# A change to a kernel

A Trainium2 kernel in Tile for eight cores. Each change is traced through the code before it is run; then its result is given, and at the end why.

## The inputs

From the reference program:

~~~python
kernel_name = 'mk_decoder_postln_d1_seqx_r8_d5aff5'
~~~

The reference program's inputs, by name, type and shape, before any split over the cores:

~~~text
x: bfloat16 [64, 64, 256]
ctx_2048: bfloat16 [64, 64, 256]
mask_1xSxS2_ff0: bfloat16 [1, 64, 64]
L0_attn_qkv: bfloat16 [256, 768]
L0_attn_o_proj: bfloat16 [256, 256]
L0_attn_gamma: bfloat16 [256]
L0_attn_beta: bfloat16 [256]
L0_xattn_Wq: bfloat16 [256, 2048]
L0_xattn_bq: bfloat16 [2048]
L0_xattn_Wk: bfloat16 [256, 512]
L0_xattn_bk: bfloat16 [512]
L0_xattn_Wv: bfloat16 [256, 512]
L0_xattn_bv: bfloat16 [512]
L0_xattn_Wo: bfloat16 [2048, 256]
L0_xattn_qn_w: bfloat16 [128]
L0_xattn_kn_w: bfloat16 [128]
L0_ffn_gate_w: bfloat16 [64, 256]
L0_ffn_gu_w: bfloat16 [64, 128, 256]
L0_ffn_dp_w: bfloat16 [64, 256, 64]
L0_ffn_sh_gate_w: bfloat16 [64, 256]
L0_ffn_sh_up_w: bfloat16 [64, 256]
L0_ffn_sh_down_w: bfloat16 [256, 64]
L0_ffn_sh_gate1_w: bfloat16 [1, 256]
~~~

## The kernel

This version passes the check below.

~~~python
import math
from contextlib import ExitStack
import concourse.bass as bass
from concourse import mybir
from concourse.kernels.custom_comms.mesh import tile_mesh_allgather_device
F32 = mybir.dt.float32
BF = mybir.dt.bfloat16
I32 = mybir.dt.int32
ALU = mybir.AluOpType
AF = mybir.ActivationFunctionType
AX = mybir.AxisListType
GROUPS = [list(range(8))]
SH = ("core_a", "core_b", "hbm")
NT = 4
def input_shard_spec():
    return {
        "x": (SH, None, None),
        "ctx_2048": (SH, None, None),
        "L0_ffn_gu_w": (None, SH, None),
        "L0_ffn_dp_w": (None, SH, None),
    }
def interleave(*gens):
    gens = list(gens)
    while gens:
        for g in list(gens):
            if next(g, "end") == "end":
                gens.remove(g)
def lock(*gens, skew=0):
    live = dict(enumerate(gens))
    step = 0
    while live:
        w = 0
        for t in list(live):
            if step >= t * skew:
                r = next(live[t], "end")
                if r == "end":
                    del live[t]
                else:
                    w += r or 0
        step += 1
        yield w
def chain(*gens):
    for g in gens:
        yield from g
def run(main, *fillers):
    for _ in main:
        for g, n in fillers:
            for _ in range(n):
                next(g, None)
def kernel(tc, ins, outs):
    nc = tc.nc
    out = outs[0]
    V, S, G, T = nc.vector, nc.scalar, nc.gpsimd, nc.tensor
    with ExitStack() as st:
        sb = st.enter_context(tc.sbuf_pool(name="const", bufs=1))
        wk = st.enter_context(tc.sbuf_pool(name="work", bufs=2))
        w4 = st.enter_context(tc.sbuf_pool(name="work4", bufs=4))
        w1 = st.enter_context(tc.sbuf_pool(name="work1", bufs=1))
        wb = st.enter_context(tc.sbuf_pool(name="big", bufs=6))
        wa = st.enter_context(tc.sbuf_pool(name="big2", bufs=2))
        wm = st.enter_context(tc.sbuf_pool(name="mid", bufs=5))
        psT = st.enter_context(tc.psum_pool(name="psT", bufs=1))
        psA = st.enter_context(tc.psum_pool(name="psA", bufs=3))
        psG = st.enter_context(tc.psum_pool(name="psG", bufs=3))
        psO = st.enter_context(tc.psum_pool(name="psO", bufs=1))
        S.preload_act_table_set("natural_log_exp_and_others")
        tpb = psT.tile([128, 2, 512], BF, name="tpb")
        tpn = [0]
        def tp_tile(shape):
            tpn[0] += 1
            n = math.prod(shape[1:])
            ap = tpb[0:shape[0], tpn[0] % 2, 0:n]
            return ap.rearrange("p (a b) -> p a b", a=shape[1]) if len(shape) == 3 else ap
        def load(name, shape, src, eng=None, dt=BF):
            t = sb.tile(shape, dt, name=name)
            (eng or nc.sync).dma_start(out=t[:], in_=src)
            return t
        xf = ins["x"].rearrange("b s h -> (b s) h")
        x_sb = load("x_sb", [128, NT, 256], xf.rearrange("(t p) h -> p t h", p=128))
        rows = sb.tile([6, 128], BF, name="rows")
        S.dma_start(out=rows[0:2, :], in_=ins["L0_attn_gamma"].rearrange("(k p) -> k p", p=128))
        S.dma_start(out=rows[2:4, :], in_=ins["L0_attn_beta"].rearrange("(k p) -> k p", p=128))
        qkv = load("qkv", [128, 2, 768], ins["L0_attn_qkv"].rearrange("(k p) n -> p k n", p=128))
        ctx = load("ctx", [128, NT, 256], ins["ctx_2048"].rearrange("b s h -> (b s) h").rearrange("(t p) h -> p t h", p=128))
        rows2 = sb.tile([4, 128], BF, name="rows2")
        S.dma_start(out=rows2[0:1, :], in_=ins["L0_xattn_qn_w"][:].unsqueeze(0))
        S.dma_start(out=rows2[1:2, :], in_=ins["L0_xattn_kn_w"][:].unsqueeze(0))
        S.dma_start(out=rows2[2:4, :], in_=ins["L0_ffn_sh_gate1_w"].rearrange("o (k p) -> (o k) p", p=128))
        Wk = load("Wk", [128, 2, 512], ins["L0_xattn_Wk"].rearrange("(k p) n -> p k n", p=128))
        brow = sb.tile([128, 3072], BF, name="brow")
        V.memset(brow[:], 0.0)
        G.dma_start(out=brow[0:1, 2048:2560], in_=ins["L0_xattn_bk"][:].unsqueeze(0))
        G.dma_start(out=brow[0:1, 2560:3072], in_=ins["L0_xattn_bv"][:].unsqueeze(0))
        G.dma_start(out=brow[0:1, 0:2048], in_=ins["L0_xattn_bq"][:].unsqueeze(0))
        msk = sb.tile([128, 64], BF, name="msk")
        for i in range(2):
            G.dma_start(out=msk[i * 64:(i + 1) * 64, :], in_=ins["mask_1xSxS2_ff0"][0])
        Wv = load("Wv", [128, 2, 512], ins["L0_xattn_Wv"].rearrange("(k p) n -> p k n", p=128))
        wo1 = load("wo1", [128, 2, 256], ins["L0_attn_o_proj"].rearrange("(k p) n -> p k n", p=128))
        gun = w1.tile([128, 8, 256], BF, name="gun")
        dpn = w1.tile([128, 32, 64], BF, name="dpn")
        gv = ins["L0_ffn_gu_w"].rearrange("e (q j) h -> j e q h", j=2)
        for j in range(2):
            nc.sync.dma_start(out=gun[j * 64:(j + 1) * 64, :, :], in_=gv[j])
        Wq = w1.tile([128, 2, 2048], BF, name="Wq", tag="wqe")
        nc.sync.dma_start(out=Wq[:], in_=ins["L0_xattn_Wq"].rearrange("(k p) n -> p k n", p=128))
        for j in range(2):
            nc.sync.dma_start(out=dpn[j * 64:(j + 1) * 64, :, :], in_=ins["L0_ffn_dp_w"][:, :, :])
        Wo = load("Wo", [128, 16, 256], ins["L0_xattn_Wo"].rearrange("(k p) n -> p k n", p=128))
        gwn = load("gwn", [64, 256], ins["L0_ffn_gate_w"][:, :])
        shn = sb.tile([128, 256], BF, name="shn")
        nc.sync.dma_start(out=shn[0:64, :], in_=ins["L0_ffn_sh_gate_w"][:, :])
        nc.sync.dma_start(out=shn[64:128, :], in_=ins["L0_ffn_sh_up_w"][:, :])
        shd = load("shd", [128, 2, 64], ins["L0_ffn_sh_down_w"].rearrange("(k p) i -> p k i", k=2))
        ident = sb.tile([128, 128], BF, name="ident")
        G.memset(ident[:], 0.0)
        G.affine_select(out=ident[:], in_=ident[:], compare_op=ALU.not_equal, fill=1.0, base=0,
                        pattern=[[-1, 128]], channel_multiplier=1)
        cm = sb.tile([128, 128], F32, name="cm")
        G.memset(cm[:], 0.0)
        G.affine_select(out=cm[:], in_=cm[:], compare_op=ALU.is_ge, fill=-1e30, base=0,
                        pattern=[[-1, 128]], channel_multiplier=1)
        G.affine_select(out=cm[:, 0:64], in_=cm[:, 0:64], compare_op=ALU.is_ge, fill=-1e30, base=63,
                        pattern=[[0, 64]], channel_multiplier=-1)
        ones = sb.tile([128, 1], BF, name="ones")
        V.memset(ones[:], 1.0)
        orow = sb.tile([128, 128], BF, name="orow")
        V.memset(orow[:], 1.0)
        e5 = sb.tile([128, 1], F32, name="e5")
        V.memset(e5[:], 1e-5)
        e6 = sb.tile([128, 1], F32, name="e6")
        V.memset(e6[:], 1e-6)
        mhalf = sb.tile([128, 4], F32, name="mhalf")
        V.memset(mhalf[:], -0.5)
        grp = {"kind": None, "prev": [], "cur": []}
        def act(kind, *a, **kw):
            i = S.activation(*a, **kw).ins
            if kind != grp["kind"]:
                grp["kind"], grp["prev"], grp["cur"] = kind, grp["cur"], []
            grp["cur"].append(i)
            for p in grp["prev"]:
                tc.add_manual_dep(i, p.name, mybir.DependencyInfo(mybir.DependencyClass.NoSync,
                                                                  mybir.DependencyReason.DATA), reason="act table group")
        def rstd_of(dst, var, eps, scale=1.0):
            act("E", dst, var, AF.Ln, bias=eps[:], scale=scale)
            act("E", dst, dst, AF.Exp, scale=-0.5)
        def pow_rstd(x, n, sfx=""):
            rs = w4.tile([128, n], F32, name=f"pw{n}{sfx}")
            G.tensor_tensor(out=rs[:], in0=x, in1=mhalf[:, 0:n], op=ALU.pow)
            return rs
        def ln_stats(y, table=False, sfx=""):
            stt = w4.tile([128, 6], F32, name="bnst" + sfx)
            V.bn_stats(out=stt[:], in_=y)
            mv = w4.tile([128, 2], F32, name="bnmv" + sfx)
            V.bn_aggr(out=mv[:], in_=stt[:])
            if not table:
                V.tensor_scalar(out=mv[:, 1:2], in0=mv[:, 1:2], scalar1=1e-5, scalar2=None, op0=ALU.add)
                return mv, pow_rstd(mv[:, 1:2], 1, sfx)
            rs = w4.tile([128, 1], F32, name="bnrs" + sfx)
            rstd_of(rs[:], mv[:, 1:2], e5)
            return mv, rs
        def ln_apply(eng, dst, y, mv, rs):
            eng.tensor_scalar(out=dst, in0=y, scalar1=mv[:, 0:1], scalar2=rs[:], op0=ALU.subtract, op1=ALU.mult)
        tpp = tp_tile([128, 6])
        T.transpose(tpp[:], rows[:], ident[0:6, 0:6])
        prA = sb.tile([128, 6], F32, name="prA")
        V.tensor_copy(out=prA[:, 0:4], in_=tpp[:, 0:4])
        gam = [prA[:, k:k + 1] for k in range(2)]
        bet = [prA[:, 2 + k:3 + k] for k in range(2)]
        xnT = sb.tile([128, 2, 512], BF, name="xnT")
        x2x = w1.tile([128, NT, 256], BF, name="x2x")
        qk1 = w1.tile([128, 4, 512], BF, name="qk1")
        v1 = sb.tile([128, NT, 256], BF, name="v1")
        def ring(t, kind, shape, dt):
            if t >= 2:
                return psG.tile(shape, dt, name="gu", tag="gu")
            return tp_tile(shape) if kind == "tp" else psA.tile(shape, dt, name=kind, tag=kind)
        def self_pre(t):
            xn = wk.tile([128, 256], BF, name="xn")
            mv, rs = ln_stats(x_sb[:, t, :], t < 2, "f" if t > 1 else "")
            ln_apply(V, xn[:], x_sb[:, t, :], mv, rs)
            G.tensor_tensor(out=x2x[:, t, :], in0=x_sb[:, t, :], in1=x_sb[:, t, :], op=ALU.add)
            yield
            tp = ring(t, "tp", [128, 2, 128], BF)
            for k in range(2):
                T.transpose(tp[:, k, :], xn[:, k * 128:(k + 1) * 128], ident[:])
            for k in range(2):
                V.tensor_scalar(out=xnT[:, k, t * 128:(t + 1) * 128], in0=tp[:, k, :], scalar1=gam[k],
                                scalar2=bet[k], op0=ALU.mult, op1=ALU.add)
            yield
        def self_proj(P):
            cs = slice(P * 256, P * 256 + 256)
            for m in range(2):
                ps = ring(2 * P, "mm", [128, 2, 256], F32)
                for n in range(2):
                    for k in range(2):
                        T.matmul(ps[:, n, :], lhsT=qkv[:, k, (m * 2 + n) * 128:(m * 2 + n + 1) * 128],
                                 rhs=xnT[:, k, cs], start=k == 0, stop=k == 1)
                S.copy(qk1[:, 2 * m:2 * m + 2, cs], ps[:])
            yield
            ps = ring(2 * P, "mm", [128, 2, 256], F32)
            for u in range(2):
                t = P * 2 + u
                for k in range(2):
                    T.matmul(ps[:, u, :], lhsT=xnT[:, k, t * 128:(t + 1) * 128],
                             rhs=qkv[:, k, 512:768], start=k == 0, stop=k == 1)
            S.copy(v1[:, P * 2:P * 2 + 2, :], ps[:])
            yield
        x1f = sb.tile([128, NT, 256], F32, name="x1f")
        x1 = sb.tile([128, NT, 256], BF, name="x1")
        x2 = x1f
        x2T = sb.tile([128, 2, 512], BF, name="x2T")
        WT = sb.tile([128, 512], BF, name="WT")
        sg = sb.tile([128, NT], F32, name="sg")
        def self_tile(t):
            ts = slice(t * 128, (t + 1) * 128)
            sps = ring(t, "mm", [128, 128], F32)
            for k in range(2):
                T.matmul(sps[:], lhsT=qk1[:, k, ts], rhs=qk1[:, 2 + k, ts], start=k == 0, stop=k == 1)
            ssb = wk.tile([128, 128], F32, name="ssb")
            V.scalar_tensor_tensor(out=ssb[:], in0=sps[:], scalar=1.0 / 16, in1=cm[:], op0=ALU.mult, op1=ALU.add)
            mx = w4.tile([128, 1], F32, name="mx1")
            V.tensor_reduce(out=mx[:], in_=ssb[:], axis=AX.X, op=ALU.max, negate=True)
            yield
            p1 = wk.tile([128, 128], BF, name="p1")
            sm = w4.tile([128, 1], F32, name="sm1")
            act("E", p1[:], ssb[:], AF.Exp, bias=mx[:], accum_out=sm[:])
            V.reciprocal(out=sm[:], in_=sm[:])
            tp = ring(t, "tp", [128, 128], BF)
            T.transpose(tp[:], p1[:], ident[:])
            pT = wk.tile([128, 128], BF, name="pT1")
            V.tensor_copy(out=pT[:], in_=tp[:])
            yield
            aps = ring(t, "mm", [128, 2, 128], F32)
            for k in range(2):
                T.matmul(aps[:, k, :], lhsT=v1[:, t, k * 128:(k + 1) * 128], rhs=pT[:], start=True, stop=True)
            aT = wk.tile([128, 2, 128], BF, name="aT1")
            S.copy(aT[:], aps[:])
            yield
            ops = ring(t, "mm", [128, 256], F32)
            for k in range(2):
                T.matmul(ops[:], lhsT=aT[:, k, :], rhs=wo1[:, k, :], start=k == 0, stop=k == 1)
            y = wk.tile([128, 256], F32, name="yf")
            V.scalar_tensor_tensor(out=y[:], in0=ops[:], scalar=sm[:], in1=x2x[:, t, :], op0=ALU.mult, op1=ALU.add)
            mv, rs = ln_stats(y[:], t < 2, "f" if t > 1 else "")
            ln_apply(V, x1[:, t, :], y[:], mv, rs)
            ln_apply(V, x1f[:, t, :], y[:], mv, rs)
            yield
        tpp = tp_tile([128, 4])
        T.transpose(tpp[:], rows2[:], ident[0:4, 0:4])
        prB = sb.tile([128, 4], F32, name="prB")
        V.tensor_copy(out=prB[:], in_=tpp[:])
        wqk = sb.tile([128, 1], F32, name="wqk")
        V.tensor_tensor(out=wqk[:], in0=prB[:, 0:1], in1=prB[:, 1:2], op=ALU.mult)
        guT = sb.tile([128, 8, 2048], BF, name="guT")
        dpT = sb.tile([128, 8, 1024], BF, name="dpT")
        def expert_weights():
            gul = w1.tile([128, 2, 8, 128], BF, name="gul")
            for k in range(2):
                for h in range(2):
                    tp = psO.tile([128, 4, 128], BF, name="mo", tag="mo")
                    for q in range(4):
                        T.transpose(tp[:, q, :], gun[:, h * 4 + q, k * 128:(k + 1) * 128], ident[:])
                    S.copy(gul[:, k, h * 4:h * 4 + 4], tp[:])
                    yield
            tile_mesh_allgather_device(tc, guT[:], gul[:].rearrange("p k q e -> p (k q e)"), "R p f -> S p R f",
                                       replica_groups=GROUPS)
            dpl = w1.tile([128, 32, 32], BF, name="dpl")
            for j in range(2):
                js = slice(j * 64, (j + 1) * 64)
                G.tensor_copy(out=dpl[js], in_=dpn[js].rearrange("p h (q j) -> p j q h", j=2)[:, j])
            tile_mesh_allgather_device(tc, dpT[:], dpl[:].rearrange("p q h -> p (q h)"), "R p f -> S p R f",
                                       replica_groups=GROUPS)
            yield
        guv = guT[:].rearrange("p r (k q e) -> p r k q e", k=2, q=8)
        dpv = dpT[:].rearrange("p r (q h) -> p q r h", q=32)
        ctxT = sb.tile([128, 2, 512], BF, name="ctxT")
        kT = sb.tile([128, 4, 512], BF, name="kT")
        v2 = sb.tile([128, NT, 512], BF, name="v2")
        def kv_tile(t):
            ts = slice(t * 128, (t + 1) * 128)
            tp = psG.tile([128, 2, 128], BF, name="gu", tag="gu")
            for k in range(2):
                T.transpose(tp[:, k, :], ctx[:, t, k * 128:(k + 1) * 128], ident[:])
            V.tensor_copy(out=ctxT[:, :, ts], in_=tp[:])
            yield
            ps = psG.tile([128, 4, 128], F32, name="gu", tag="gu")
            psf = ps[:].rearrange("p k d -> p (k d)")
            T.matmul(psf, lhsT=orow[:], rhs=brow[:, 2048:2560], start=True, stop=False)
            for k in range(2):
                T.matmul(psf, lhsT=ctxT[:, k, ts], rhs=Wk[:, k, :], start=False, stop=k == 1)
            ksq = wk.tile([128, 4, 128], BF, name="ksq")
            S.activation(ksq[:], ps[:], AF.Square)
            kss = w4.tile([128, 4], F32, name="kss")
            V.tensor_reduce(out=kss[:], in_=ksq[:], axis=AX.X, op=ALU.add)
            V.tensor_scalar(out=kss[:], in0=kss[:], scalar1=128e-6, scalar2=None, op0=ALU.add)
            kss = pow_rstd(kss[:], 4)
            kn = wk.tile([128, 4, 128], BF, name="kn")
            V.tensor_tensor(out=kn[:], in0=ps[:], in1=kss[:].unsqueeze(2).to_broadcast([128, 4, 128]), op=ALU.mult)
            yield
            tp = psG.tile([128, 4, 128], BF, name="gu", tag="gu")
            for k in range(4):
                T.transpose(tp[:, k, :], kn[:, k, :], ident[:])
            S.activation(kT[:, :, ts], tp[:], AF.Copy, scale=wqk[:])
            ps = psG.tile([128, 512], F32, name="gu", tag="gu")
            T.matmul(ps[:], lhsT=orow[:], rhs=brow[:, 2560:3072], start=True, stop=False)
            for k in range(2):
                T.matmul(ps[:], lhsT=ctxT[:, k, ts], rhs=Wv[:, k, :], start=False, stop=k == 1)
            S.copy(v2[:, t, :], ps[:])
            yield
        gwT = sb.tile([128, 2, 65], BF, name="gwT")
        shT = sb.tile([128, 2, 128], BF, name="shT")
        sdT = sb.tile([64, 2, 128], BF, name="sdT")
        def small_weights():
            tp = psO.tile([128, 2, 64], BF, name="mo", tag="mo")
            for k in range(2):
                T.transpose(tp[:, k, :], gwn[:, k * 128:(k + 1) * 128], ident[0:64, 0:64])
            V.tensor_copy(out=gwT[:, :, 0:64], in_=tp[:])
            V.tensor_copy(out=gwT[:, :, 64], in_=prB[:, 2:4])
            tp = psO.tile([128, 2, 128], BF, name="mo", tag="mo")
            for k in range(2):
                T.transpose(tp[:, k, :], shn[:, k * 128:(k + 1) * 128], ident[:])
            V.tensor_copy(out=shT[:], in_=tp[:])
            sps = psO.tile([64, 2, 128], BF, name="mo", tag="mo")
            for k in range(2):
                T.transpose(sps[:, k, :], shd[:, k, :], ident[:])
            V.tensor_copy(out=sdT[:], in_=sps[:])
            yield
        def cross_tile(t):
            def early(shape):
                return (psA if t < 2 else psG).tile(shape, F32, name="mm", tag="mm" if t < 2 else "gu")
            tp = tp_tile([128, 2, 128]) if t < 2 else psG.tile([128, 2, 128], BF, name="gu", tag="gu")
            for k in range(2):
                T.transpose(tp[:, k, :], x1[:, t, k * 128:(k + 1) * 128], ident[:])
            x1T = wk.tile([128, 2, 128], BF, name="x1T")
            V.tensor_copy(out=x1T[:], in_=tp[:])
            yield 0.5
            qT = wb.tile([128, 2, 16, 64], BF, name="qT", tag="b")
            sq = wb.tile([128, 2, 16, 64], BF, name="sq", tag="b")
            for g in range(4):
                ps = early([128, 4, 128])
                for h in range(4):
                    hh = slice((g * 4 + h) * 128, (g * 4 + h + 1) * 128)
                    T.matmul(ps[:, h, :], lhsT=brow[:, hh], rhs=orow[:], start=True, stop=False)
                    for k in range(2):
                        T.matmul(ps[:, h, :], lhsT=Wq[:, k, hh], rhs=x1T[:, k, :], start=False, stop=k == 1)
                qs = qT[:, :, g * 4:(g + 1) * 4, :]
                S.copy(qs.rearrange("p b h s -> p h b s"), ps[:].rearrange("p h (b s) -> p h b s", b=2))
                (V if g else G).tensor_tensor(out=sq[:, :, g * 4:(g + 1) * 4, :], in0=qs, in1=qs, op=ALU.mult)
                if g % 2:
                    yield 1.0
            ss = early([128, 8, 2])
            for j in range(8):
                for b in range(2):
                    T.matmul(ss[:, j, b:b + 1], lhsT=sq[:, b, 2 * j:2 * j + 2, :].rearrange("p h s -> p (h s)"),
                             rhs=ones[:], start=True, stop=True)
            rq = w4.tile([128, 16], F32, name="rq")
            rstd_of(rq[:], ss[:].rearrange("p j b -> p (j b)"), e6, 1.0 / 128)
            yield 1.0
            s2 = wb.tile([128, 16, 64], F32, name="s2", tag="b")
            for hf in range(2):
                ps = psA.tile([128, 8, 64], F32, name="mm", tag="mm")
                for jj in range(4):
                    j = hf * 4 + jj
                    for b in range(2):
                        T.matmul(ps[:, jj * 2 + b, :],
                                 lhsT=qT[:, b, 2 * j:2 * j + 2, :].rearrange("p h s -> p (h s)"),
                                 rhs=kT[:, j // 2, t * 128 + b * 64:t * 128 + b * 64 + 64], start=True, stop=True)
                h8 = slice(hf * 8, hf * 8 + 8)
                V.tensor_tensor(out=s2[:, h8, :], in0=ps[:],
                                in1=rq[:, h8].unsqueeze(2).to_broadcast([128, 8, 64]), op=ALU.mult)
                G.tensor_tensor(out=s2[:, h8, :], in0=s2[:, h8, :],
                                in1=msk[:].unsqueeze(1).to_broadcast([128, 8, 64]), op=ALU.add)
                yield 1.0
            mx = w4.tile([128, 16], F32, name="mx2")
            p = wm.tile([128, 16, 64], BF, name="p2", tag="m")
            sm = w4.tile([128, 16], F32, name="sm2")
            pT = wm.tile([128, 8, 128], BF, name="pT2", tag="m")
            for hf in range(2):
                h8 = slice(hf * 8, hf * 8 + 8)
                V.tensor_reduce(out=mx[:, h8], in_=s2[:, h8, :], axis=AX.X, op=ALU.max, negate=t < 2 and hf == 1)
                if t > 1 or hf == 0:
                    V.tensor_tensor(out=s2[:, h8, :], in0=s2[:, h8, :],
                                    in1=mx[:, h8].unsqueeze(2).to_broadcast([128, 8, 64]), op=ALU.subtract)
                yield 1.5
            act("E", p[:, 0:8, :], s2[:, 0:8, :], AF.Exp)
            if t > 1:
                act("E", p[:, 8:16, :], s2[:, 8:16, :], AF.Exp)
            else:
                for i in range(8, 16):
                    act("E", p[:, i, :], s2[:, i, :], AF.Exp, bias=mx[:, i:i + 1])
            yield 0.0
            for hf in range(2):
                h8 = slice(hf * 8, hf * 8 + 8)
                V.tensor_reduce(out=sm[:, h8], in_=p[:, h8, :], axis=AX.X, op=ALU.add)
                V.reciprocal(out=sm[:, h8], in_=sm[:, h8])
                G.tensor_tensor(out=p[:, h8, :], in0=p[:, h8, :],
                                in1=sm[:, h8].unsqueeze(2).to_broadcast([128, 8, 64]), op=ALU.mult)
            yield 1.5
            for hf in range(2):
                tp = tp_tile([128, 4, 128])
                for jj in range(4):
                    j = hf * 4 + jj
                    T.transpose(tp[:, jj, :], p[:, 2 * j:2 * j + 2, :].rearrange("p b e -> p (b e)"), ident[:])
                S.copy(pT[:, hf * 4:hf * 4 + 4, :], tp[:])
            yield 1.0
            aT = wa.tile([128, 16, 128], BF, name="aT2", tag="a")
            for kp in range(2):
                pss = [psA.tile([128, 2, 256], F32, name="mm", tag="mm") for b in range(2)]
                for kk in range(2):
                    kv = kp * 2 + kk
                    for b in range(2):
                        T.matmul(pss[b][:, kk, :], lhsT=v2[b * 64:b * 64 + 64, t, kv * 128:(kv + 1) * 128],
                                 rhs=pT[b * 64:b * 64 + 64, 2 * kv:2 * kv + 2, :].rearrange("p j c -> p (j c)"),
                                 start=True, stop=True)
                for b in range(2):
                    o = aT[:, kp * 8:kp * 8 + 8, b * 64:b * 64 + 64]
                    i = pss[b][:].rearrange("p k (h s) -> p (k h) s", s=64)
                    S.copy(o, i)
            yield 1.0
            ops = psA.tile([128, 256], F32, name="mm", tag="mm")
            for h in range(16):
                T.matmul(ops[:], lhsT=aT[:, h, :], rhs=Wo[:, h, :], start=h == 0, stop=h == 15)
            y = wk.tile([128, 256], F32, name="y")
            V.tensor_tensor(out=y[:], in0=ops[:], in1=x1f[:, t, :], op=ALU.add)
            mv, rs = ln_stats(y[:])
            x2b = wk.tile([128, 256], BF, name="x2b")
            ln_apply(V, x2b[:], y[:], mv, rs)
            ln_apply(V, x2[:, t, :], y[:], mv, rs)
            yield 1.5
            ts = slice(t * 128, (t + 1) * 128)
            tp = tp_tile([128, 2, 128])
            for k in range(2):
                T.transpose(tp[:, k, :], x2b[:, k * 128:(k + 1) * 128], ident[:])
            V.tensor_copy(out=x2T[:, :, ts], in_=tp[:])
            lps = psA.tile([128, 65], F32, name="mm", tag="mm")
            for k in range(2):
                T.matmul(lps[:], lhsT=x2T[:, k, ts], rhs=gwT[:, k, :], start=k == 0, stop=k == 1)
            lg = wk.tile([128, 65], F32, name="lg")
            V.tensor_copy(out=lg[:], in_=lps[:])
            yield 0.5
            m8 = w4.tile([128, 8], F32, name="m8")
            V.max(out=m8[:], in_=lg[:, 0:64])
            zap = wk.tile([128, 64], F32, name="zap")
            V.match_replace(out=zap[:], in_to_replace=m8[:], in_values=lg[:, 0:64], imm_value=-1e30)
            V.tensor_tensor(out=zap[:], in0=zap[:], in1=lg[:, 0:64], op=ALU.not_equal)
            nm = w4.tile([128, 1], F32, name="nm")
            de = wk.tile([128, 64], F32, name="de")
            sgt = sg[:, t:t + 1]
            if t < 2:
                V.tensor_scalar(out=nm[:], in0=m8[:, 0:1], scalar1=-1.0, scalar2=None, op0=ALU.mult)
                act("E", de[:], lg[:, 0:64], AF.Exp, bias=nm[:])
                V.tensor_scalar(out=sgt, in0=lg[:, 64:65], scalar1=-80.0, scalar2=None, op0=ALU.max)
                act("E", sgt, sgt, AF.Exp, scale=-1.0)
                V.tensor_scalar(out=sgt, in0=sgt, scalar1=1.0, scalar2=None, op0=ALU.add)
                V.reciprocal(out=sgt, in_=sgt)
            else:
                V.tensor_scalar(out=nm[:], in0=m8[:, 0:1], scalar1=-0.5, scalar2=None, op0=ALU.mult)
                th = wk.tile([128, 65], F32, name="ee")
                act("S", th[:, 0:64], lg[:, 0:64], AF.Tanh, bias=nm[:], scale=0.5)
                act("S", th[:, 64:65], lg[:, 64:65], AF.Tanh, scale=0.5)
                V.tensor_scalar(out=sgt, in0=th[:, 64:65], scalar1=0.5, scalar2=0.5, op0=ALU.mult, op1=ALU.add)
                V.tensor_scalar(out=de[:], in0=th[:, 0:64], scalar1=-1.0, scalar2=1.0, op0=ALU.mult, op1=ALU.add)
                V.reciprocal(out=de[:], in_=de[:])
                V.scalar_tensor_tensor(out=de[:], in0=th[:, 0:64], scalar=1.0, in1=de[:], op0=ALU.add, op1=ALU.mult)
            V.tensor_tensor(out=de[:], in0=de[:], in1=zap[:], op=ALU.mult)
            s8 = w4.tile([128, 1], F32, name="s8")
            V.tensor_reduce(out=s8[:], in_=de[:], axis=AX.X, op=ALU.add)
            V.reciprocal(out=s8[:], in_=s8[:])
            w = wk.tile([128, 2, 64], BF, name="w")
            V.tensor_scalar(out=w[:], in0=de[:].unsqueeze(1).to_broadcast([128, 2, 64]), scalar1=s8[:],
                            scalar2=None, op0=ALU.mult)
            yield 1.0
            tp = tp_tile([128, 128])
            T.transpose(tp[:], w[:].rearrange("p j e -> p (j e)"), ident[:])
            V.tensor_copy(out=WT[:, ts], in_=tp[:])
            yield 0.5
        outv = out.rearrange("b s h -> (b s) h").rearrange("(r t p) h -> p r t h", r=8, t=NT)
        def moe(t0, nt):
            hs = slice(t0 * 128, (t0 + nt) * 128)
            N = nt * 128
            nq = 2 // nt
            st = {}
            def gu_tile(n, shape=(128, 2, 256)):
                if t0 and n % 5 > 1:
                    return psA.tile(list(shape), F32, name="gu", tag="mm")
                return psG.tile(list(shape), F32, name="gu", tag="gu")
            def shared():
                gus = gu_tile(0, (64, 2, N))
                for g in range(2):
                    for k in range(2):
                        T.matmul(gus[:, g, :], lhsT=shT[:, k, g * 64:(g + 1) * 64], rhs=x2T[:, k, hs],
                                 start=k == 0, stop=k == 1)
                ssl = wk.tile([64, N], BF, name="ssl")
                act("S", ssl[:], gus[:, 0, :], AF.Silu)
                sit = wk.tile([64, N], BF, name="sit")
                V.tensor_tensor(out=sit[:], in0=gus[:, 1, :], in1=ssl[:], op=ALU.mult)
                st["ysh"] = ysh = w1.tile([128, nt, 256], F32, name=f"ysh{t0}")
                ps = gu_tile(1, (128, nt, 256))
                for u in range(nt):
                    T.matmul(ps[:, u, :], lhsT=sit[:, u * 128:(u + 1) * 128], rhs=sdT[:].rearrange("p k h -> p (k h)"),
                             start=True, stop=True)
                for u in range(nt):
                    V.scalar_tensor_tensor(out=ysh[:, u, :], in0=ps[:, u, :], scalar=sg[:, t0 + u:t0 + u + 1],
                                           in1=x2[:, t0 + u, :], op0=ALU.mult, op1=ALU.add)
                yield
            def experts():
                st["ops"] = ops = psO.tile([128, nt, 8, 32], F32, name="mo", tag="mo")
                for n in range(32 // nq):
                    gu = gu_tile(n, (128, 2, nq, N))
                    for j in range(nq):
                        q = n * nq + j
                        for g in range(2):
                            for k in range(2):
                                T.matmul(gu[:, g, j, :], lhsT=guv[:, g * 4 + q // 8, k, q % 8, :], rhs=x2T[:, k, hs],
                                         start=k == 0, stop=k == 1)
                    sl = w4.tile([128, nq, N], BF, name="sl")
                    act("S", sl[:], gu[:, 0], AF.Silu)
                    sw = w4.tile([128, nq, N], BF, name="sw")
                    (V if t0 or n % 4 == 3 else G).tensor_tensor(out=sw[:], in0=sl[:], op=ALU.mult,
                                                            in1=WT[:, hs].unsqueeze(1).to_broadcast([128, nq, N]))
                    it = w4.tile([128, nq, N], BF, name="it")
                    V.tensor_tensor(out=it[:], in0=gu[:, 1], in1=sw[:], op=ALU.mult)
                    for j in range(nq):
                        q = n * nq + j
                        for u in range(nt):
                            T.matmul(ops[:, u], lhsT=it[:, j, u * 128:(u + 1) * 128], rhs=dpv[:, q],
                                     start=q == 0 and u == 0, stop=q == 31, skip_group_check=True)
                    yield
            def end():
                ops, ysh = st["ops"], st["ysh"]
                ob = w1.tile([128, nt, 256], BF, name=f"ob{t0}")
                for u in range(nt):
                    y = wk.tile([128, 256], F32, name="y")
                    V.tensor_tensor(out=y[:], in0=ops[:, u].rearrange("p r h -> p (r h)"), in1=ysh[:, u, :], op=ALU.add)
                    mv, rs = ln_stats(y[:])
                    ln_apply(V, ob[:, u, :], y[:], mv, rs)
                for u in range(nt):
                    every = (wa if t0 < 2 else wb).tile([128, 8, 256], BF, name="every", tag="a" if t0 < 2 else "b")
                    tile_mesh_allgather_device(tc, every[:], ob[:, u, :], "R p f -> S p R f", replica_groups=GROUPS)
                    nc.sync.dma_start(out=outv[:, :, t0 + u, :], in_=every[:])
                yield
            return shared(), experts(), end()
        pairs = [(0, 1), (2, 3)]
        def front(P):
            a, b = pairs[P]
            yield from lock(self_pre(a), self_pre(b))
            yield from self_proj(P)
            yield from lock(self_tile(a), self_tile(b))
        def kvs(P):
            a, b = pairs[P]
            yield from lock(kv_tile(a), kv_tile(b))
        def trace(g, n=None):
            while n is None or n > 0:
                if next(g, "end") == "end":
                    return
                n = n - 1 if n else n
        run(front(0), (kvs(0), 1))
        trace(expert_weights())
        trace(small_weights())
        c0 = lock(cross_tile(0), cross_tile(1), skew=1)
        c1 = lock(cross_tile(2), cross_tile(3), skew=1)
        fill = chain(kvs(1), front(1))
        for _ in range(7):
            next(c0)
            trace(fill, 2)
        trace(fill)
        shA, moA, endA = moe(0, 2)
        shB, moB, endB = moe(2, 1)
        shC, moC, endC = moe(3, 1)
        m0 = chain(shA, moA)
        trace(c0)
        trace(c1, 5)
        for _ in range(3):
            trace(m0, 4)
            trace(c1, 1)
        trace(c1, 2)
        for _ in c1:
            trace(m0, 3)
        trace(m0)
        trace(shB)
        trace(moB, 2)
        trace(endA)
        trace(moB)
        trace(shC)
        trace(moC, 2)
        trace(endB)
        trace(moC)
        trace(endC)
~~~

## The check

Each version is built for the chip and then run in the instruction-level simulator with its race detector on. The run must end, and the outputs must be finite and agree with the reference within bounds. A version can fail by a data race, a semaphore race, a deadlock, NaN or inf, wrong values, a read of memory that it has not written, or a refusal by the build. The simulator fills memory that was never written with NaN and refuses most reads of bytes that still belong to an earlier tile. Tile gives a tile its slot at its first write; tiles of one tag take their slots in the order in which the code first writes them, while other ready work may be reordered; a deadlock over slots is found when the kernel is built.

## Change 1, to the kernel above

~~~diff
--- before.py
+++ after.py
@@ -555,25 +555,27 @@
                 if next(g, "end") == "end":
                     return
                 n = n - 1 if n else n
-        run(front(0), (kvs(0), 1))
-        trace(expert_weights())
-        trace(small_weights())
+        run(front(0), (front(1), 1))
+        fill = chain(kvs(0), kvs(1))
         c0 = lock(cross_tile(0), cross_tile(1), skew=1)
         c1 = lock(cross_tile(2), cross_tile(3), skew=1)
-        fill = chain(kvs(1), front(1))
-        for _ in range(7):
+        for _ in range(6):
             next(c0)
-            trace(fill, 2)
+            trace(fill, 1)
         trace(fill)
+        late = chain(expert_weights(), small_weights())
+        trace(late)
         shA, moA, endA = moe(0, 2)
         shB, moB, endB = moe(2, 1)
         shC, moC, endC = moe(3, 1)
         m0 = chain(shA, moA)
+        trace(c0, 3)
+        trace(c1, 2)
+        trace(c0, 2)
+        trace(c1, 3)
+        trace(c0, 2)
+        trace(c1, 3)
         trace(c0)
-        trace(c1, 5)
-        for _ in range(3):
-            trace(m0, 4)
-            trace(c1, 1)
         trace(c1, 2)
         for _ in c1:
             trace(m0, 3)
~~~

### Trace

1. The diff, in order.
   - `run(front(0), (front(1), 1))` replaces `kvs(0)` as filler with `front(1)`. It touches `xn`, `ssb`, `p1`, `pT1`, `aT1`, `yf` (bufs 2), psA `mm` and psG `gu`.
   - `fill` becomes `chain(kvs(0), kvs(1))`, taken one step after each of six `next(c0)`. It touches `ctxT`, `kT`, `v2`, `gu`.
   - `expert_weights` and `small_weights` move behind the fill. They touch `mo`, `guT`, `dpT`, `gwT`, `shT`, `sdT`.
   - `c0` and `c1` are now interleaved 3/2/2/3/2/3/rest/2. This touches `b`, `m`, `a`, `mm`, `gu`, `tpb`.
   - The three `trace(m0, 4)` calls are gone. No shape, pool or operand is altered.

2. Does `front(1)` finish inside `run`? `lock(self_pre…)` yields 3 times, because the step that ends both generators also yields. `self_proj` yields 2 and `lock(self_tile…)` yields 5. That is 10 for the main and 10 for the filler, one for one. The filler's ninth `next` runs the fourth `self_tile` stage, so `x1` and `x1f` of tiles 2 and 3 are traced before `run` returns.

3. Do four self tiles over two slots deadlock? The code now writes xn0, xn1, xn2, xn3 before any transpose reads xn0.
   - xn2 needs xn0 released. That takes `T.transpose(tp[:, k, :], xn[...])` of tile 0, which writes `tpb` and reads only xn0 and `ident`. It waits on nothing of tiles 2 or 3, and ready work may pass the blocked write.
   - ssb2 waits for the exp of tile 0, which reads ssb0 and `mx1` (4 slots). All of these activations are kind "E", so `grp["prev"]` is empty and adds no edge.
   - pT1 of tile 2 waits for aps0 in psA, whose order is sps0, sps1, aps0, aps1 and so on, all of tiles 0 and 1.
   - aT1 of tile 2 waits for ops0, and `yf` is read within its own stage.
   - Tiles 2 and 3 take PSUM through `if t >= 2: return psG.tile`, and their statistics have the suffix "f". Front 0 therefore never waits on front 1, and there is no cycle.

4. Is `kT` written before its first read?
   - c0 has skew 1. Call 1 gives tile 0 stage 1; call 5 gives tile 0 stage 5 and tile 1 stage 4; call 6 gives stages 6 and 5.
   - The first reader is `rhs=kT[:, j // 2, ...]` in stage 5.
   - Fill steps 1, 2, 3 run kv stages 1, 2, 3 of tiles 0 and 1, so `S.activation(kT[:, :, ts], ...)` and `S.copy(v2[:, t, :], ps[:])` stand after call 3. Fill step 4 is the empty end step.
   - Steps 5 and 6 are stages 1 and 2 of `kvs(1)`, and `trace(fill)` completes it. c1 reaches stage 5 for tile 2 only later. Each reader follows its writer.

5. Do the kv slots hold? `ksq` is read within its stage. `kn` goes from stage 2 to stage 3, two tiles over two slots, and `kvs(1)` starts after `kvs(0)` ends. In `gu` each tile is evacuated in the stage that allocates it. c0 uses psA through `early` with t < 2, so the two streams do not share a PSUM tag.

6. Are the late weights late? `gwT` is first read in stage 14, `rhs=gwT[:, k, :]`. At `trace(late)` c0 has made six calls, so tile 0 is at stage 6. `shT`, `sdT`, `guT`, `dpT` are read only by `moe`, traced later. Each `mo` tile is evacuated by a copy before the next. `prB` is written above. The two weight gathers keep their order and still precede those of `end()`. The body of the gather helper is not printed.

7. The interleaving of c0 and c1.
   - c0 +3: tile 0 stages 7–9, tile 1 stages 6–8.
   - c1 +2: tile 2 stages 1–2, tile 3 stage 1.
   - c0 +2: tile 0 stages 10–11, tile 1 stages 9–10.
   - c1 +3: tile 2 stages 3–5, tile 3 stages 2–4.
   - c0 +2: tile 0 stages 12–13, tile 1 stages 11–12.
   - c1 +3: tile 2 stages 6–8, tile 3 stages 5–7.
   - c0 rest: to stage 16 in both tiles.
   - c1 +2: tile 2 stages 9–10, tile 3 stages 8–9.

8. Tag `b`, six slots. c0 writes qT0, sq0, qT1, sq1, s2_0, s2_1. qT2 and sq2 come in c1 step 2. By then the code has passed the last reads of qT0 (stage 6), sq0, sq1 (stage 4) and qT1 (tile 1 stage 6, c0 step 7). qT3 and sq3 take the other two of these four. s2_2 is first written in c1 step 5, after c0 step 11, and the exps reading s2_0 and s2_1 stood in c0 steps 9 and 10. Six is enough.

9. Other tags with four tiles alive.
   - x1T0 and x1T1 are last read in stage 3, passed by c0 step 4.
   - `rq`, `mx2`, `sm2` have four slots for four tiles.
   - Tag `m` (5): p0, p1, pT0, pT1, and p2 arrives in c1 step 9, after c0 has ended.
   - `aT2`, `x2b`, `lg`, `w` of c1 come after c0 has ended.
   - psA `mm` tiles never outlive a stage, stage 12 taking two at a time. Their evacuations in c0 and c1 need only the slots just checked and those of `y`, which is read within its own stage.

10. Is `tpb` safe with a new alternation? `tpn[0] % 2` picks a half of one 2 KiB tile, so both halves share a bank. Accesses to this one tile are tracked and ordered in code order, so a half may repeat without harm, and same-bank pairs of two engines are serialized. The Trainium skill's PSUM page says a 2-byte transpose overwrites and never accumulates. No accumulation lives in that bank.

11. Could the activation groups form a cycle? Every "E" activation of c0 and c1 (stage 4, stage 9, and stage 15 for t < 2) now comes before `m0`, since c1 step 10 is tile 3 stage 9. The first "S" is Silu in `shared()` or later Tanh, and it waits on the E list. No E waits on an S.

12. Does `m0` start with its data? It reads `x2T` and `WT` of tiles 0 and 1, `sg` and `x2`, all written by `trace(c0)`. c1 has eight steps left with three of `m0` each, and `trace(m0)` takes the rest. `x2 = x1f`: stage 13 reads `x1f[:, t, :]` before overwriting the same tile, as a tracked dependency. The tail is untouched.

13. Weighing. The riskiest new access is the stage-5 read of `kT`, closed by the third `trace(fill, 1)`. Next is the four-tile use of two `xn` slots, closed by the transposes of tiles 0 and 1, which wait on nothing of tiles 2 or 3. No fault is found; what remains is the unprinted gather helper and the builder's scheduler. The forecast is that the version should pass.

Verdict before the run: it passes the check (chance of passing: 86 in 100).

### Result

The version passed the check.

## Why change 1 passed

A near version read memory that it had not written, or went out of bounds:

~~~text
concourse.bass_interp.WorkerFailure: Worker process crashed during simulation: 1 (exit code 1), 2 (exit code 1), 3 (exit code 1), 4 (exit code 1), 5 (exit code 1), 6 (exit code 1), 7 (exit code 1), 8 (exit code 1)
Worker 1 raised RuntimeError: Attempt to read data for sbuf tensor kT_216 (id: 45) accessed memory that's uninitialized
(The other workers' errors are in this exception's `raised`, and on stderr.)
~~~

From that version to this one:

~~~diff
--- before.py
+++ after.py
@@ -563,4 +563,5 @@
             next(c0)
             trace(fill, 1)
+        trace(fill)
         late = chain(expert_weights(), small_weights())
         trace(late)
~~~

The place that could most easily break is `kT` for tiles 2 and 3. `kv_tile` writes it in its third stage, `S.activation(kT[:, :, ts], tp[:], AF.Copy, scale=wqk[:])`, and `cross_tile` reads it in its fifth.

With `fill = chain(kvs(0), kvs(1))`, each `kvs` takes four steps: three stages and the empty end step of `lock`. The six `trace(fill, 1)` calls therefore cover all of `kvs(0)` and only stages 1 and 2 of `kvs(1)`. The bare `trace(fill)` after the loop emits the rest, including the `kT` and `v2` writes of tiles 2 and 3.

The near version differs only by lacking that line, and nothing later advances `fill`. Those writes are never emitted, and the run reports `kT_216` as uninitialized. The message names no slice; by the code the first such read is likely that of tile 2, in the fifth step of `c1`.

The rule comes from the code: an instruction exists only if its generator is advanced. Tile orders emitted accesses; it cannot supply a missing write. In the earlier kernel seven `trace(fill, 2)` calls gave 14 steps, all of `kvs(1)` (4) and `front(1)` (10), so `trace(fill)` added nothing there. Here it carries two steps.

The trace in hindsight. The forecast was right. Step 4 decided it: it counted "Steps 5 and 6 are stages 1 and 2 of `kvs(1)`" and named `trace(fill)` as what completes it, which is the line the near version lacks. Step 13 credits the `kT` read to "the third `trace(fill, 1)`"; that covers tiles 0 and 1, while tiles 2 and 3 rest on the bare `trace(fill)` of step 4. The recounts hold: ten steps per `front`, the `b` slots, and eight remaining steps of `c1`. Step 6 rested on the unprinted gather helper, and step 3 on the scheduler passing a blocked `xn` write. The pass settles both doubts for the build and the simulator; a chip was not run.

To carry over. When a change alters how often a filler generator is advanced, count its steps, including the empty end steps, against the number of advances, and find the line that drains the remainder before the first reader of what it writes.
